# A change to a kernel

A Trainium2 kernel in raw Bass. Each change is traced through the code before it is run; then its result is given, and at the end why.

## The inputs

From the reference program:

~~~python
kernel_name = 'mk_decoder_preln_d2_seqx_r8_3a37de'
~~~

The reference program's inputs, by name, type and shape:

~~~text
x: float32 [4, 256, 256]
ctx_1024: float32 [4, 256, 128]
fside_BxSx2_0: float32 [4, 256, 2]
L0_attn_norm1_w: float32 [256]
L0_attn_in_proj_w: float32 [256, 1288]
L0_attn_conv_w: float32 [768, 4]
L0_attn_conv_b: float32 [768]
L0_attn_dt_bias: float32 [8]
L0_attn_A_log: float32 [8]
L0_attn_D_param: float32 [8]
L0_attn_mixer_norm_w: float32 [512]
L0_attn_out_proj_w: float32 [512, 256]
L0_attn_norm2_w: float32 [256]
L0_attn_gate_w: float32 [256, 704]
L0_attn_up_w: float32 [256, 704]
L0_attn_down_w: float32 [704, 256]
L0_xattn_Wq: float32 [256, 256]
L0_xattn_Wkv: float32 [128, 512]
L0_xattn_Wout: float32 [256, 256]
L0_xattn_bout: float32 [256]
L0_ffn_router_w: float32 [256, 8]
L0_ffn_Wa: float32 [8, 256, 128]
L0_ffn_Wb: float32 [8, 128, 256]
L1_attn_Wq: float32 [256, 256]
L1_attn_Wk: float32 [256, 256]
L1_attn_Wv: float32 [256, 512]
L1_attn_Wq_exp: float32 [8, 32, 192]
L1_attn_Wk_exp: float32 [8, 32, 192]
L1_attn_Wgate: float32 [32, 4]
L1_attn_Wg: float32 [256, 512]
L1_attn_Wo: float32 [512, 256]
L1_xattn_Wq: float32 [128, 128]
L1_xattn_bq: float32 [128]
L1_xattn_Wk: float32 [128, 128]
L1_xattn_bk: float32 [128]
L1_ffn_router_w: float32 [256, 32]
L1_ffn_router_bias: float32 [32]
L1_ffn_w_gate: float32 [32, 256, 128]
L1_ffn_w_up: float32 [32, 256, 128]
L1_ffn_w_down: float32 [32, 128, 256]
L1_ffn_sw_gate: float32 [256, 256]
L1_ffn_sw_up: float32 [256, 256]
L1_ffn_sw_down: float32 [256, 256]
~~~

## The kernel

This version passes the check below. Parts that the changes do not touch are left out, as marked.

~~~python
from contextlib import ExitStack
import concourse.bass as bass
from concourse import mybir
F32 = mybir.dt.float32
BF16 = mybir.dt.bfloat16
ALU = mybir.AluOpType
ACT = mybir.ActivationFunctionType
AX = mybir.AxisListType
P = 128
B, T, D = 4, 256, 256
NT = T // P
KD = D // P
CD = 128
STREAMS = 2
# ... lines 15 to 20 left out
NCH = (DI + 2 * NS) // P
INTER = 704
# ... lines 23 to 28 stand in the diff
VW = AV + 1
RH = 3
ME, MG, MTK, MTG = 32, 8, 8, 4
# ... lines 32 to 36 left out
        self.number, self.count, self.freed, self.bank, self.before, self.final = {}, {}, {}, {}, {}, False
class Keys:
    def __init__(self, s, turn, plan, did, psum):
        self.s, self.turn, self.plan, self.did, self.psum = s, turn, plan, did, psum[s]
        self.taken, self.holder, self.latest = {}, {}, 3
    def take(self, name, banks=(0, 1, 2, 3)):
        after = [n for n in banks if n > self.latest] if self.latest in banks else list(banks)
        b = after[0] if after else banks[0]
        if len(banks) > 1:
            self.latest = b
        before = self.holder.get(b)
        self.holder[b] = name
        self.plan.bank[name] = b
        if before is None:
            return self.psum[:, b, :], None
        return self.psum[:, b, :], self.ready(*self.plan.freed[before]) if self.plan.final else None
    def bank(self, name):
        return self.psum[:, self.plan.bank.get(name, 0), :]
    def step(self, engine, name=None, frees=None):
        n = self.taken[engine] = self.taken.get(engine, 0) + 1
        if name is not None:
            assert self.plan.number.setdefault((engine, name), n) == n, (engine, name)
        if frees is not None:
            self.plan.number[engine, "frees", frees] = n
            self.plan.freed[frees] = (engine, "frees", frees)
        if not self.plan.final:
            self.plan.count[engine] = max(self.plan.count.get(engine, 0), n)
        return self.did[engine][self.s], 1
    def name_last(self, engine, name):
        self.plan.number[engine, name] = self.taken[engine]
    def last(self, engine):
        return self.did[engine][self.s], self.taken[engine]
    def ready(self, engine, *name):
        if not self.plan.final:
            return self.did[engine][self.s], 1
        return self.did[engine][self.s], self.plan.number[(engine, *name)]
def build(nc, plan, io, out):
    with ExitStack() as ctx:
        xall = ctx.enter_context(nc.sbuf_tensor("xall", [P, PAIRS, STREAMS, NT * D], F32))
        ident = ctx.enter_context(nc.sbuf_tensor("ident", [P, P], F32))
        five_blocks(nc, plan, io, xall, ident)
        grouped_experts(nc, io, out, xall, ident)
def five_blocks(nc, plan, io, xall, ident):
    with ExitStack() as ctx:
        def sb(name, shape, dt=F32):
            return ctx.enter_context(nc.sbuf_tensor(name, shape, dt))
        def sem(name):
            return ctx.enter_context(nc.semaphore(name))
# ... lines 85 to 114 left out
        bq = sb("bq", [P, 1])
# ... lines 116 to 132 stand in the diff
            d = {}
            for n, shape in dict(X=[P, NT, D], XN=[P, NT, D], H=[P, NT, D], AT=[P, KD, T], CT=[P, T],
# ... lines 135 to 137 left out
        did = {e: [sem(f"{e}_did{s}") for s in range(STREAMS)] for e in ("tensor", "vector", "scalar", "pool")}
        loaded = [sem(f"loaded{s}") for s in range(STREAMS)]
# ... lines 140 to 145 stand in the diff
        s_pool = sem("pool_consts")
        s_ang = sem("angles")
        s_sin = sem("sines")
        s_half = sem("halved")
        s_exp = sem("negated")
        def view(s, at, shape, dt=F32):
            n = 1
            for m in shape[1:]:
                n *= m
            words = n if dt == F32 else n // 2
            assert at + words <= WORDS, (at, shape)
            v = per[s][0][0:shape[0], at:at + words]
            if dt != F32:
                v = v.bitcast(dt)
            if len(shape) == 3:
                v = v.rearrange("p (a b) -> p a b", b=shape[2])
            if len(shape) == 4:
                v = v.rearrange("p (a b c) -> p a b c", b=shape[2], c=shape[3])
            if len(shape) == 5:
                v = v.rearrange("p (a b c d) -> p a b c d", b=shape[2], c=shape[3], d=shape[4])
            return v
# ... lines 167 to 169 left out
        for s in range(STREAMS):
# ... lines 171 to 199 left out
            b.QS = view(s, 512, [P, NT, D])
# ... lines 201 to 216 stand in the diff
            b.f = [view(s, 1280 + 16 * k, [P, NT, FE]) for k in range(10)]
# ... lines 218 to 220 left out
            b.AV = view(s, 1024, [P, NT, AH, VW])
# ... lines 222 to 224 left out
            b.RW = view(s, 3200, [P, NT, AH, AR])
# ... lines 226 to 244 stand in the diff
            b.TK = view(s, 256, [P, T])
            b.TP = view(s, 512, [P, NT, T])
# ... lines 247 to 255 stand in the diff
        def turn_end(engine, turn):
            for e, n in plan.count.items():
                for s in range(STREAMS):
                    engine.wait_ge(did[e][s], n)
            engine.nop().then_inc(arrived, 1)
        @block.sync
        def _(sp):
# ... lines 263 to 271 left out
            sp.dma_start(posn[:, :, :], io["pos"]).then_inc(w_loaded["small"], 16)
            def load(K, b):
                sp.dma_start(b.X[:, :, :], io["x"][K.s][K.turn]).then_inc(loaded[K.s], 16)
# ... lines 275 to 293 stand in the diff
                w_loaded["mamba"], 16)
# ... lines 295 to 303 left out
            with sp.Fori(0, PAIRS) as turn:
# ... lines 305 to 307 left out
                for stage in (rot_rows, mom_rows):
                    for K, b in zip(K2, bufs):
# ... lines 310 to 316 stand in the diff
        def _(act):
            for n, t, src in (
# ... lines 319 to 388 left out
            def mamba_out(K, b):
# ... lines 390 to 394 left out
                for j in range(2):
                    act.wait_ge(*K.ready("tensor", f"ynT{j}"))
                    for k in (2 * j, 2 * j + 1):
                        nc.scalar.activation(b.YT[:, k, :], K.bank(f"ynT{j}")[:, (k % 2) * T:(k % 2 + 1) * T], ACT.Copy,
                                             scale=mixn[:, k:k + 1]).then_inc(
# ... lines 400 to 406 left out
                for k in range(KD):
                    nc.scalar.activation(b.AT[:, k, :], K.bank("h2T")[:, k * T:(k + 1) * T], ACT.Copy,
                                         scale=norm2[:, k:k + 1]).then_inc(*K.step("scalar", f"h2T{k}", frees="h2T"))
                for j in range(KG):
# ... lines 411 to 414 left out
                    nc.scalar.activation(b.MTH[0:m, j % 2, :], K.bank(f"gu{j}")[0:m, 0:T], ACT.Tanh,
                                         scale=0.5).then_inc(*K.step("scalar", f"thg{j}"))
            def rot_in(K, b):
                turned(K, b, "xT")
                act.wait_ge(*K.ready("pool", "v_pad"))
                act.wait_ge(*K.ready("tensor", "xv"))
# ... lines 421 to 445 stand in the diff
                        rot_values(K, b, p // 4 - 1)
                rot_values(K, b, NPAIR // 4 - 1)
            def rot_out(K, b):
                turned(K, b, "xoF")
            def rot_values(K, b, g):
# ... lines 451 to 453 left out
                nc.scalar.copy(b.OT[g % 2][:, :, :].rearrange("p e t -> p (e t)"), K.bank(("xo", g))).then_inc(
                    *K.step("scalar", ("oT", g), frees=("xo", g)))
            def low_rank(K, b):
# ... lines 457 to 470 left out
            def mom_in(K, b):
# ... lines 472 to 476 left out
                for i in range(NT):
                    act.wait_ge(*K.ready("tensor", f"av{i}"))
                    nc.scalar.copy(b.AV[:, i, :, 0:AV], K.bank(f"av{i}").rearrange("p (h d) -> p h d", d=AV)).then_inc(
# ... lines 480 to 483 left out
                nc.scalar.copy(b.MKT[:, :], K.bank("amT")[0:AH * AR, 0:T]).then_inc(
                    *K.step("scalar", "mask_rows", frees="amT"))
            def mom_project(K, b, h):
                m = RH * AD
# ... lines 488 to 498 stand in the diff
                nc.scalar.copy(b.MB[:, :, :].rearrange("p e t -> p (e t)"), K.bank(("aem", h))[0:m, :]).then_inc(
                    *K.step("scalar", ("masks", h), frees=("aem", h)))
            def mom_heads(K, b):
# ... lines 502 to 533 left out
            def feat(K, b):
# ... lines 535 to 544 left out
                nc.scalar.copy(b.TPT[:, :, :].rearrange("p k t -> p (k t)"), K.bank("tpT")).then_inc(
# ... lines 546 to 549 left out
            act.wait_ge(s_half, 2)
# ... lines 551 to 558 stand in the diff
                act.wait_ge(started, turn + 1)
        @block.tensor
        def _(pe):
            def take(K, name, banks=(0, 1, 2, 3)):
                ps, wait = K.take(name, banks)
                if wait is not None:
                    pe.wait_ge(*wait)
                return ps
            def mm(out, lhsT, rhs, first, last):
                return nc.tensor.matmul(out, lhsT, rhs, start=first, stop=last)
            def turn_tiles(K, name, src, cols=KD, banks=(0, 1, 2, 3), c0=0):
                ps = take(K, name, banks)
                for k in range(cols):
                    for i in range(NT):
                        last = nc.tensor.transpose(ps[:, k * T + i * P:k * T + (i + 1) * P],
                                                   src[:, i, (c0 + k) * P:(c0 + k + 1) * P], ident[:, :])
                last.then_inc(*K.step("tensor", name))
            def mamba_in(K, b):
# ... lines 577 to 635 left out
            def mamba_out(K, b):
# ... lines 637 to 659 left out
                for i in range(NT):
                    for j in range(KG):
                        m = min(P, INTER - j * P)
# ... lines 663 to 668 stand in the diff
                    for i in range(NT):
# ... lines 670 to 676 stand in the diff
                ps = take(K, "xq")
                for i in range(NT):
                    for k in range(KD):
                        last = mm(ps[:, i * D:(i + 1) * D], b.AT[:, k, i * P:(i + 1) * P], w_xq[:, k, :],
# ... lines 681 to 729 stand in the diff
                    K.name_last("tensor", ("xo", g4))
                    pe.wait_ge(*K.ready("scalar", ("oT", g4)))
                    ps = take(K, ("xoT", g4), (0, 1, 2))
                    for e in range(2):
                        for i in range(NT):
                            last = nc.tensor.transpose(ps[:, (2 * e + i) * P:(2 * e + i + 1) * P],
                                                       b.OT[g4 % 2][:, e, i * P:(i + 1) * P], ident[:, :])
                    last.then_inc(*K.step("tensor", ("xoT", g4)))
            def rot_out(K, b):
# ... lines 739 to 747 left out
            def low_rank(K, b):
# ... lines 749 to 804 left out
            def mom_project(K, b, h):
# ... lines 806 to 816 left out
                for rh in range(2):
                    last = mm(ps[0:m, rh * T:(rh + 1) * T], spread[:, 2 * h + rh, :], b.MKT[:, :], True, True)
# ... lines 819 to 832 stand in the diff
                ps = take(K, ("am", h), (0, 1, 2))
                for i in range(NT):
                    last = nc.tensor.transpose(ps[0:AR, i * P:(i + 1) * P], b.AMX[:, i, :], ident[:, :])
                last.then_inc(*K.step("tensor", ("am", h)))
            def mom_heads(K, b):
                for h in range(-1, AH):
                    if h + 1 < AH:
# ... lines 840 to 856 stand in the diff
                        for i in range(NT):
                            pe.wait_ge(*K.ready("scalar", ("aoT", h, AR // 2 - 1)))
                            ps = take(K, ("aoT", h, i), (0, 1, 2))
                            for q in range(AR):
                                last = nc.tensor.transpose(ps[:, q * VW:(q + 1) * VW], b.AOT[:, q, i * P:(i + 1) * P],
                                                           ident[0:VW, 0:VW])
# ... lines 863 to 926 left out
        def _(dve):
# ... lines 928 to 1086 left out
            def rot_in(K, b):
# ... lines 1088 to 1090 left out
                rotate(K, b, "xk", b.KR, "k_turned")
                normalised(K, b, 2)
# ... lines 1093 to 1099 stand in the diff
                                                K.bank(("xs", p, i)).rearrange("p (e t) -> p e t", e=2), AX.X, ALU.max,
                                                ).then_inc(*K.step("vector", frees=("xs", p, i)))
                dve.wait_ge(*K.last("vector"))
                nc.vector.tensor_scalar(b.MX[:, :, :], b.MX[:, :, :], -1.0, None, ALU.mult).then_inc(
                    *K.step("vector", "x_max"))
                dve.wait_ge(*K.ready("tensor", "xm"))
                nc.vector.tensor_copy(b.NMT[:, :], K.bank("xm")[0:XH, 0:T]).then_inc(
# ... lines 1107 to 1113 stand in the diff
                        dve.wait_ge(*K.last("vector"))
                    nc.vector.reciprocal(b.RD[:, :, :], ps[:, :, :, XD]).then_inc(*K.step("vector"))
# ... lines 1116 to 1122 stand in the diff
                    K.name_last("vector", f"x_heads{g4}")
            def add_block(K, b, name, wait=None):
                dve.wait_ge(*K.ready("tensor", name))
                nc.vector.tensor_tensor(b.X[:, :, :].rearrange("p i d -> p (i d)"), K.bank(name),
                                        b.X[:, :, :].rearrange("p i d -> p (i d)"), ALU.add).then_inc(
                                            *K.step("vector", frees=name))
                dve.wait_ge(*K.last("vector"))
            def rot_out(K, b):
                dve.wait_ge(*K.ready("pool", "x_bias"))
                add_block(K, b, "xout")
            def low_rank(K, b):
# ... lines 1134 to 1234 left out
            def mom_project(K, b, h):
                m = RH * AD
                dve.wait_ge(*K.ready("tensor", ("aek", h)))
# ... lines 1238 to 1244 stand in the diff
                    dve.wait_ge(*K.ready("tensor", ("as", h, q)))
                    nc.vector.tensor_reduce(b.AMX[:, :, q:q + 1], K.bank(("as", h, q)).rearrange(
                        "p (i t) -> p i t", i=NT), AX.X, ALU.max).then_inc(*K.step("vector", frees=("as", h, q)))
                dve.wait_ge(*K.last("vector"))
                nc.vector.tensor_scalar(b.AMX[:, :, :], b.AMX[:, :, :], -1.0, None, ALU.mult).then_inc(
                    *K.step("vector", ("a_max", h)))
            def mom_rows_out(K, b, h):
                dve.wait_ge(*K.ready("tensor", ("am", h)))
                nc.vector.tensor_copy(b.ANT[:, :], K.bank(("am", h))[0:AR, 0:T]).then_inc(
# ... lines 1254 to 1264 left out
            def mom_heads(K, b):
# ... lines 1266 to 1318 left out
            for f in range(2):
                nc.vector.tensor_scalar(ang[:, :, f:4:2], posn[:, :, :], [1.0, 0.01][f], None, ALU.mult).then_inc(
                    s_half, 1)
            dve.wait_ge(s_half, 2)
            nc.vector.tensor_scalar(ang[:, :, 4:8], ang[:, :, 0:4], HALF_PI, None, ALU.add).then_inc(s_ang, 1)
            nc.vector.tensor_scalar(cw[:, :, :], cw[:, :, :], 0.5, None, ALU.mult).then_inc(s_half, 1)
# ... lines 1325 to 1333 stand in the diff
            with dve.Fori(0, PAIRS) as turn:
                K2 = keys(turn)
                for stage in (mamba_in, mamba_ssd, mamba_out, rot_in, rot_max, rot_heads, rot_out, low_rank, mom_in,
                              mom_heads, mom_out, feat):
                    for K, b in zip(K2, bufs):
                        stage(K, b)
# ... lines 1340 to 1342 left out
        def _(pool):
            def power(K, out, base, name):
                pool.wait_ge(*K.last("pool"))
                nc.gpsimd.tensor_tensor(out, base, pw[:, :], ALU.pow).then_inc(*K.step("pool", name))
            def inverse_deviation(K, b, q):
                pool.wait_ge(*K.ready("vector", f"stat{q}1"))
                nc.gpsimd.tensor_scalar(b.ve, b.mv[:, :, 1], 1e-5, None, ALU.add).then_inc(*K.step("pool"))
                power(K, b.rstd, b.ve, f"rstd{q}")
            def mamba_in(K, b):
                inverse_deviation(K, b, 1)
# ... lines 1353 to 1361 left out
            def mamba_ssd(K, b):
# ... lines 1363 to 1379 left out
            def mamba_out(K, b):
# ... lines 1381 to 1386 left out
                nc.gpsimd.tensor_tensor(b.X[:, :, :], b.X[:, :, :], b.H1[:, :, :], ALU.add).then_inc(
                    *K.step("pool", "x_h1"))
            def rot_in(K, b):
                pool.wait_ge(*K.ready("tensor", "down"))
                nc.gpsimd.memset(b.V1[:, :, :, :].rearrange("p i h d -> p (i h) d")[:, :, XD:XD + 1], 1.0).then_inc(
                    *K.step("pool"))
# ... lines 1393 to 1398 stand in the diff
                                        bout[:, :].unsqueeze(1).broadcast_to([P, NT, D]), ALU.add).then_inc(
                                            *K.step("pool", "x_bias"))
            def low_rank(K, b):
# ... lines 1402 to 1404 left out
                pool.wait_ge(*K.last("pool"))
# ... lines 1406 to 1423 stand in the diff
            nc.gpsimd.memset(w_al[:, :, :], 0.0).then_inc(s_fill, 1)
            pool.wait_ge(s_c, n + 1)
            nc.gpsimd.affine_select(out=ident[:, :], in_=ident[:, :], compare_op=ALU.not_equal, fill=1.0, base=0,
                                    pattern=[[-1, P]], channel_multiplier=1).then_inc(s_const, 1)
            nc.gpsimd.affine_select(out=le[:, :], in_=le[:, :], compare_op=ALU.is_ge, fill=0.0, base=0,
                                    pattern=[[1, P]], channel_multiplier=-1).then_inc(s_c, 1)
            nc.gpsimd.affine_select(out=gt[:, :], in_=gt[:, :], compare_op=ALU.is_gt, fill=0.0, base=0,
                                    pattern=[[-1, P]], channel_multiplier=1).then_inc(s_const, 1)
            nc.gpsimd.affine_select(out=below[:, :, :], in_=below[:, :, :], compare_op=ALU.is_gt, fill=0.0, base=0,
                                    pattern=[[1, 4], [-1, 4]], channel_multiplier=0).then_inc(s_const, 1)
# ... lines 1434 to 1444 stand in the diff
                K2 = keys(turn)
                for stage in (mamba_in, mamba_ssd, mamba_out, rot_in, rot_out, low_rank, mom_in, mom_heads, feat):
                    for K, b in zip(K2, bufs):
                        stage(K, b)
                turn_end(pool, turn)
                pool.wait_ge(started, turn + 1)
def grouped_experts(nc, io, out, xall, ident):
    TT = B * NT
# ... lines 1453 to 1456 left out
    with ExitStack() as ctx:
        def sb(name, shape, dt=F32):
            return ctx.enter_context(nc.sbuf_tensor(name, shape, dt))
        def sem(name):
            return ctx.enter_context(nc.semaphore(name))
        X = xall[:, :, :, :].rearrange("p a b (i d) -> p (a b i) d", d=D)
        XN = sb("g_xn", [P, TT, D])
# ... lines 1464 to 1481 left out
        g4 = [sb(f"g_g{n}", [P, TT * MG]) for n in range(6)]
# ... lines 1483 to 1773 left out
~~~

## The check

Each version is built for the chip and then run in the instruction-level simulator with its race detector on. The run must end, and the outputs must be finite and agree with the reference within bounds. A version can fail by a data race, a semaphore race, a deadlock, NaN or inf, wrong values, a read of memory that it has not written, or a refusal by the build. The simulator fills memory that was never written with NaN and refuses most reads of bytes that still belong to an earlier tile.

## Change 1, to the kernel above

~~~diff
--- before.py
+++ after.py
@@ -23,6 +23,10 @@
 KG = -(-INTER // P)
 XH, XD = 32, 8
 NPAIR = XH // 2
+HT = 12
+XT3 = -(-XH // HT)
+SHIFT = 96
+QSLOTS = 4
 FE = 8
 AH, AD, AR, AS = 8, 32, 6, 2
 AV = 64
@@ -116,17 +120,14 @@
         bk = sb("bk", [P, 1])
         le = sb("le", [P, P])
         gt = sb("gt", [P, P])
-        ones = sb("ones", [P, P], BF16)
-        head4 = sb("head4", [P, 4])
-        head16 = sb("head16", [P, 4, 4])
+        head12 = sb("head12", [SHIFT, HT])
+        mem3 = sb("mem3", [SHIFT, RH])
         below = sb("below", [P, 4, 4])
         spread = sb("spread", [AH * AR, AH * 2, RH * AD], BF16)
         sincos = sb("sincos", [P, PAIRS, STREAMS, NT * 8])
-        ang = sb("ang", [P, B * NT, 8])
-        posn = sb("posn", [P, B * NT, 2])
         pw = sb("pw", [P, 2])
         psum = [ctx.enter_context(nc.psum_tensor(f"psum{s}", [P, 4, 512], F32)) for s in range(STREAMS)]
-        WORDS = 11776
+        WORDS = 12840
         per = []
         for s in range(STREAMS):
             a = sb(f"arena{s}", [P, WORDS])
@@ -140,6 +141,7 @@
         arrived = sem("turn_ended")
         started = sem("turn_started")
         rowed = [sem(f"rowed{s}") for s in range(STREAMS)]
+        slot_rows = [[sem(f"slot_rows{s}{k}") for k in range(QSLOTS)] for s in range(STREAMS)]
         w_loaded = {n: sem(f"w_{n}") for n in ("small", "mamba", "rot", "fexp", "mom", "feat")}
         s_const = sem("constants")
         s_fill = sem("filled_consts")
@@ -201,16 +203,16 @@
             b.KR = view(s, 1024, [P, NT, D])
             b.QR = view(s, 1536, [P, NT, D])
             b.V1 = view(s, 2048, [P, NT, XH, 32])
-            b.KT = view(s, 4096, [P, 2, T])
-            b.QB = view(s, 4608, [P, 2, T], BF16)
-            b.QBLK = view(s, 4864, [P, 2, 4, T])
-            b.KBLK = view(s, 6912, [P, 2, 4, T], BF16)
-            b.MX = view(s, 7936, [P, NT, XH])
-            b.NMT = view(s, 8000, [XH, T], BF16)
-            b.NMR = view(s, 8128, [P, 2, 4, T], BF16)
-            b.PT = [view(s, 9152 + 1024 * k, [P, NT, 2, T]) for k in range(2)]
+            b.KT = view(s, 4096, [SHIFT + 1, XT3, T])
+            b.QT = view(s, 4864, [SHIFT, XT3, T])
+            b.KTB = view(s, 5632, [SHIFT, XT3, T], BF16)
+            b.QMB = [view(s, 6016 + 256 * k, [SHIFT, 2, T], BF16) for k in range(2)]
+            b.MX = view(s, 6528, [P, NT, XH])
+            b.NMT = view(s, 6592, [XH, T])
+            b.QM = [view(s, 6848 + 512 * k, [SHIFT + 1, 2, T]) for k in range(QSLOTS)]
+            b.PT = [view(s, 8896 + 1024 * k, [P, NT, 2, T]) for k in range(3)]
             b.OT = [view(s, 1024 + 512 * k, [P, 2, T]) for k in range(2)]
-            b.RD = view(s, 11200, [P, 4, 4])
+            b.RD = view(s, 11968, [P, 4, 4])
             b.O = view(s, 0, [P, NT, D])
             b.FH = [view(s, 512 * k, [P, 2, T]) for k in range(2)]
             b.SQF = view(s, 1024, [P, D])
@@ -226,19 +228,18 @@
             b.MK = view(s, 3296, [P, NT, AH, AR])
             b.MKT = view(s, 3392, [AH * AR, T], BF16)
             b.AO = view(s, 3520, [P, NT, AH * AV])
-            b.QE = [view(s, 4544 + 512 * k, [RH * AD, 2, T]) for k in range(2)]
-            b.KE = [view(s, 5568 + 512 * k, [RH * AD, 2, T]) for k in range(2)]
-            b.QEB = [view(s, 6592 + 256 * k, [RH * AD, 2, T], BF16) for k in range(2)]
-            b.KEB = [view(s, 7104 + 256 * k, [RH * AD, 2, T], BF16) for k in range(2)]
-            b.MB = view(s, 7616, [RH * AD, 2, T])
-            b.VM = [view(s, 8128 + 520 * k, [P, NT, 4, VW]) for k in range(2)]
-            b.ANR = [view(s, 9168 + 256 * k, [P, 2, T], BF16) for k in range(2)]
-            b.ANT = view(s, 2064, [AR, T], BF16)
-            b.AMX = view(s, 2192, [P, NT, AR])
-            b.CO = view(s, 2204, [P, AR])
-            b.TMP = view(s, 2212, [P, AR, AV])
-            b.APT = [view(s, 9680 + 512 * k, [P, NT, T]) for k in range(1)] + [view(s, 2600, [P, NT, T])]
-            b.AOT = view(s, 10192, [VW, AR, T])
+            b.QE = [view(s, 4544 + 1536 * k, [SHIFT + 1, 2, RH, T]) for k in range(2)]
+            b.KE = [view(s, 7616 + 512 * k, [SHIFT + 1, 2, T]) for k in range(2)]
+            b.QEB = view(s, 8640, [SHIFT, 2, RH, T], BF16)
+            b.KEB = view(s, 9408, [SHIFT, 2, T], BF16)
+            b.VM = [view(s, 9664 + 520 * k, [P, NT, 4, VW]) for k in range(2)]
+            b.APT = [b.XN, view(s, 10704, [P, NT, T])]
+            b.AOT = view(s, 11216, [VW, AR, T])
+            b.MB = b.H[0:SHIFT, :, :]
+            b.ANT = view(s, 2064, [AR, T])
+            b.AMX = view(s, 2320, [P, NT, AR])
+            b.CO = view(s, 2332, [P, AR])
+            b.TMP = view(s, 2338, [P, AR, AV])
             b.AG = view(s, 4544, [P, NT, AH * AV])
             b.AYT = view(s, 5568, [P, AH * AV // P, T])
             b.TQ = view(s, 0, [P, T])
@@ -247,9 +248,10 @@
             b.TPT = view(s, 1024, [P, NT, T])
             b.ts = [view(s, 1536 + 2 * k, [P, NT]) for k in range(4)]
             bufs.append(b)
+        ang = view(0, 0, [P, B * NT, 8])
+        posn = view(0, 64, [P, B * NT, 2])
         block = ctx.enter_context(nc.Block())
-        ROWS_ROT, ROWS_MOM = 8 * 16, AR * 16
-        CONSTS = 5
+        CONSTS = 6
         N_SMALL, N_MAMBA, N_ROT, N_FEXP, N_MOM, N_FEAT = 10, 6, 3, 3, 15, 2
         def keys(turn):
             return [Keys(s, turn, plan, did, psum) for s in range(STREAMS)]
@@ -275,19 +277,16 @@
                 sp.dma_start(b.CT[:, :], io["ctx"][K.s][K.turn]).then_inc(loaded[K.s], 16)
             def rot_rows(K, b):
                 sp.wait_ge(*K.ready("vector", "xnm"))
-                for hf in range(2):
-                    for g in range(4):
-                        r = 16 * hf + 4 * g
-                        sp.dma_start(b.NMR[32 * g:32 * g + 1, hf, :, :],
-                                     b.NMT[r:r + 4, :]).then_inc(rowed[K.s], 16)
+                for p in range(NPAIR):
+                    if p >= QSLOTS:
+                        sp.wait_ge(*K.ready("tensor", ("xt", p - QSLOTS, NT - 1)))
+                    sp.dma_start(b.QM[p % QSLOTS][SHIFT:SHIFT + 1, :, :], b.NMT[2 * p:2 * p + 2, :]).then_inc(
+                        slot_rows[K.s][p % QSLOTS], 16)
             def mom_rows(K, b):
                 for h in range(AH):
                     sp.wait_ge(*K.ready("vector", f"anm{h}"))
-                    for g in range(3):
-                        for rh in range(2):
-                            r = 3 * rh + g
-                            sp.dma_start(b.ANR[h % 2][32 * g:32 * g + 1, rh, :],
-                                         b.ANT[r:r + 1, :]).then_inc(rowed[K.s], 16)
+                    sp.dma_start(b.QE[h % 2][SHIFT:SHIFT + 1, :, :, :].rearrange("p a g t -> p (a g) t"),
+                                 b.ANT[:, :]).then_inc(rowed[K.s], 16)
             sp.dma_start(w_in[:, :, :], io["L0_attn_in_proj_w"].rearrange("(k p) n -> p k n", p=P)).then_inc(
                 w_loaded["mamba"], 16)
             sp.dma_start(w_mo[:, :, :], io["L0_attn_out_proj_w"].rearrange("(k p) n -> p k n", p=P)).then_inc(
@@ -310,7 +309,8 @@
                         stage(K, b)
                 turn_end(sp, turn)
                 sp.wait_ge(arrived, 5)
-                for c in [c for e in did.values() for c in e] + loaded + rowed + [arrived]:
+                for c in [c for e in did.values() for c in e] + loaded + rowed + [c for s in slot_rows for c in s] + [
+                        arrived]:
                     sp.sem_clear(c)
                 sp.nop().then_inc(started, 1)
         @block.scalar
@@ -421,25 +421,43 @@
                 for i in range(NT):
                     nc.scalar.copy(b.V1[:, i, :, 0:XD], K.bank("xv")[:, i * D:(i + 1) * D].rearrange(
                         "p (h d) -> p h d", d=XD)).then_inc(*K.step("scalar", f"v{i}", frees="xv"))
-                act.wait_ge(*K.ready("tensor", "xkT"))
-                kt = K.bank("xkT").rearrange("p (f t) -> p f t", f=2)
-                nc.scalar.copy(b.KT[:, :, :], kt).then_inc(*K.step("scalar", "kT"))
-                for a in range(4):
-                    nc.scalar.activation(b.KBLK[:, :, a, :], kt, ACT.Copy, scale=head4[:, a:a + 1]).then_inc(
-                        *K.step("scalar", f"k_heads{a}", frees="xkT"))
-                act.wait_ge(*K.ready("tensor", "xqT"))
-                qt = K.bank("xqT").rearrange("p (f t) -> p f t", f=2)
-                nc.scalar.copy(b.QB[:, :, :], qt).then_inc(*K.step("scalar", "q_low"))
-                for a in range(4):
-                    nc.scalar.activation(b.QBLK[:, :, a, :], qt, ACT.Copy, scale=head4[:, a:a + 1]).then_inc(
-                        *K.step("scalar", f"q_heads{a}", frees="xqT"))
-            def rot_heads(K, b):
+                for n, t in (("xkT", b.KT), ("xqT", b.QT)):
+                    for c in range(2):
+                        act.wait_ge(*K.ready("tensor", f"{n}{c}"))
+                        if c == 0:
+                            nc.scalar.copy(t[0:SHIFT, 0:2, :].rearrange("p f t -> p (f t)"),
+                                           K.bank(f"{n}0")[0:SHIFT, :]).then_inc(
+                                               *K.step("scalar", f"{n}0", frees=f"{n}0"))
+                        else:
+                            m = D - 2 * SHIFT
+                            nc.scalar.copy(t[0:m, 2, :], K.bank(f"{n}1")[0:m, 0:T]).then_inc(
+                                *K.step("scalar", f"{n}1", frees=f"{n}1"))
+            def masked_pair(K, b, p, out, name):
+                for e in range(2):
+                    h = 2 * p + e
+                    nc.scalar.activation(out[0:SHIFT, e, :], b.QT[:, h // HT, :], ACT.Copy,
+                                         scale=head12[:, h % HT:h % HT + 1]).then_inc(
+                                             *K.step("scalar", (name, p) if e else None))
+            def rot_max(K, b):
+                act.wait_ge(*K.last("scalar"))
+                act.wait_ge(*K.ready("pool", "k_pad"))
                 for p in range(NPAIR):
                     if p >= 2:
-                        act.wait_ge(*K.ready("tensor", ("weighed", p - 2)))
+                        act.wait_ge(*K.ready("tensor", ("xs", p - 2)))
+                    masked_pair(K, b, p, b.QMB[p % 2], "q_low")
+            def rot_heads(K, b):
+                for p in range(QSLOTS - 1):
+                    masked_pair(K, b, p, b.QM[p], "q_masked")
+                for p in range(NPAIR):
+                    if p + QSLOTS - 1 < NPAIR:
+                        if p >= 1:
+                            act.wait_ge(*K.ready("tensor", ("xt", p - 1, NT - 1)))
+                        masked_pair(K, b, p + QSLOTS - 1, b.QM[(p + QSLOTS - 1) % QSLOTS], "q_masked")
+                    if p >= 3:
+                        act.wait_ge(*K.ready("tensor", ("weighed", p - 3)))
                     for k in range(NT):
                         act.wait_ge(*K.ready("tensor", ("xt", p, k)))
-                        nc.scalar.activation(b.PT[p % 2][:, k, :, :].rearrange("p e t -> p (e t)"),
+                        nc.scalar.activation(b.PT[p % 3][:, k, :, :].rearrange("p e t -> p (e t)"),
                                              K.bank(("xt", p, k)), ACT.Exp, scale=XD ** -0.5).then_inc(
                                                  *K.step("scalar", ("weights", p, k), frees=("xt", p, k)))
                     if p >= 4 and p % 4 == 0:
@@ -488,11 +506,10 @@
                 act.wait_ge(*K.ready("tensor", ("aeq", h)))
                 if h >= 2:
                     act.wait_ge(*K.ready("tensor", ("at", h - 2, AR - 1)))
-                src = K.bank(("aeq", h))[0:m, :]
-                nc.scalar.copy(b.QE[h % 2][:, :, :].rearrange("p e t -> p (e t)"), src).then_inc(
-                    *K.step("scalar", ("qe", h)))
-                nc.scalar.copy(b.QEB[h % 2][:, :, :].rearrange("p e t -> p (e t)"), src).then_inc(
-                    *K.step("scalar", ("qe_low", h), frees=("aeq", h)))
+                for g in range(RH):
+                    nc.scalar.activation(b.QE[h % 2][0:m, :, g, :], K.bank(("aeq", h))[0:m, :].rearrange(
+                        "p (e t) -> p e t", e=2), ACT.Copy, scale=mem3[:, g:g + 1]).then_inc(
+                            *K.step("scalar", ("qe", h) if g == RH - 1 else None, frees=("aeq", h)))
                 act.wait_ge(*K.ready("tensor", ("aem", h)))
                 if h >= 1:
                     act.wait_ge(*K.ready("vector", ("ke", h - 1)))
@@ -551,8 +568,8 @@
             act.wait_ge(s_const, CONSTS)
             with act.Fori(0, PAIRS) as turn:
                 K2 = keys(turn)
-                for stage in (mamba_in, mamba_ssd, mamba_out, rot_in, rot_heads, rot_out, low_rank, mom_in,
-                              mom_heads, mom_out, feat):
+                for stage in (mamba_in, mamba_ssd, mamba_out, rot_in, rot_max, rot_heads, rot_out,
+                              low_rank, mom_in, mom_heads, mom_out, feat):
                     for K, b in zip(K2, bufs):
                         stage(K, b)
                 turn_end(act, turn)
@@ -663,6 +680,16 @@
                         last = mm(ps[:, i * D:(i + 1) * D], b.MA[0:m, j, i * P:(i + 1) * P], w_down[0:m, j, :],
                                   j == 0, j == KG - 1)
                 last.then_inc(*K.step("tensor", "down"))
+            def turn_heads(K, name, src):
+                for c in range(2):
+                    ps = take(K, f"{name}{c}")
+                    for n in range(2 if c == 0 else 1):
+                        c0 = (2 * c + n) * SHIFT
+                        m = min(SHIFT, D - c0)
+                        for i in range(NT):
+                            last = nc.tensor.transpose(ps[0:m, n * T + i * P:n * T + (i + 1) * P],
+                                                       src[:, i, c0:c0 + m], ident[:, :])
+                    last.then_inc(*K.step("tensor", f"{name}{c}"))
             def rot_in(K, b):
                 for n, c in (("xk", 0), ("xv", D)):
                     ps = take(K, n)
@@ -670,7 +697,7 @@
                         last = mm(ps[:, i * D:(i + 1) * D], b.CT[:, i * P:(i + 1) * P], w_xkv[:, c:c + D], True, True)
                     last.then_inc(*K.step("tensor", n))
                 pe.wait_ge(*K.ready("vector", "k_turned"))
-                turn_tiles(K, "xkT", b.KR)
+                turn_heads(K, "xkT", b.KR)
                 pe.wait_ge(*K.ready("vector", "xn21"))
                 turn_tiles(K, "xT", b.XN)
                 pe.wait_ge(*K.ready("scalar", "xT"))
@@ -681,49 +708,45 @@
                                   k == 0, k == KD - 1)
                 last.then_inc(*K.step("tensor", "xq"))
                 pe.wait_ge(*K.ready("vector", "q_turned"))
-                turn_tiles(K, "xqT", b.QR)
-            def pair(p):
-                return p // 8, p % 4, 2 * (p // 4 % 2)
+                turn_heads(K, "xqT", b.QR)
             def rot_max(K, b):
-                pe.wait_ge(*K.ready("scalar", "k_heads3"))
-                pe.wait_ge(*K.ready("scalar", "q_low"))
+                pe.wait_ge(*K.ready("pool", "k_low"))
                 for p in range(NPAIR):
-                    hf, g, a = pair(p)
-                    r = slice(32 * g, 32 * g + 32)
+                    pe.wait_ge(*K.ready("scalar", ("q_low", p)))
                     for i in range(NT):
                         ps = take(K, ("xs", p, i), (0, 1, 2))
-                        mm(ps, b.QB[r, hf, i * P:(i + 1) * P], b.KBLK[r, hf, a:a + 2, :].rearrange("p a t -> p (a t)"),
-                           True, True).then_inc(*K.step("tensor", ("xs", p, i)))
+                        for e in range(2):
+                            last = mm(ps[:, e * T:(e + 1) * T], b.QMB[p % 2][:, e, i * P:(i + 1) * P],
+                                      b.KTB[:, (2 * p + e) // HT, :], True, True)
+                        last.then_inc(*K.step("tensor", ("xs", p, i)))
+                    K.name_last("tensor", ("xs", p))
                 pe.wait_ge(*K.ready("vector", "x_max"))
                 ps = take(K, "xm", (0, 1, 2))
                 for i in range(NT):
                     last = nc.tensor.transpose(ps[0:XH, i * P:(i + 1) * P], b.MX[:, i, :], ident[:, :])
                 last.then_inc(*K.step("tensor", "xm"))
             def rot_heads(K, b):
-                pe.wait_ge(*K.ready("scalar", "q_heads3"))
-                pe.wait_ge(rowed[K.s], ROWS_ROT)
                 for p in range(NPAIR + 1):
                     if p < NPAIR:
-                        hf, g, a = pair(p)
-                        r = slice(32 * g, 32 * g + 32)
+                        pe.wait_ge(*K.ready("scalar", ("q_masked", p)))
+                        pe.wait_ge(slot_rows[K.s][p % QSLOTS], 16 * (p // QSLOTS + 1))
                         for k in range(NT):
                             ps = take(K, ("xt", p, k), (0, 1, 2))
-                            mm(ps, ones[32 * g:32 * g + 1, :],
-                               b.NMR[32 * g:32 * g + 1, hf, a:a + 2, :].rearrange("p a t -> p (a t)"), True, False)
-                            mm(ps, b.KT[r, hf, k * P:(k + 1) * P], b.QBLK[r, hf, a:a + 2, :].rearrange(
-                                "p a t -> p (a t)"), False, True).then_inc(*K.step("tensor", ("xt", p, k)))
+                            mm(ps, b.KT[:, 2 * p // HT, k * P:(k + 1) * P],
+                               b.QM[p % QSLOTS][:, :, :].rearrange("p e t -> p (e t)"), True, True).then_inc(
+                                   *K.step("tensor", ("xt", p, k)))
                     if p >= 1:
                         weigh(K, b, p - 1)
             def weigh(K, b, p):
-                hf, g, a = pair(p)
+                g = p % 4
                 if p % 4 == 0:
                     take(K, ("xo", p // 4), (3,))
                 ps = K.bank(("xo", p // 4))
                 pe.wait_ge(*K.ready("scalar", ("weights", p, 1)))
                 for e in range(2):
                     for k in range(NT):
-                        last = mm(ps[32 * g:32 * g + 32, e * T:(e + 1) * T], b.V1[:, k, 16 * hf + 4 * g + a + e, :],
-                                  b.PT[p % 2][:, k, e, :], k == 0, k == NT - 1)
+                        last = mm(ps[32 * g:32 * g + 32, e * T:(e + 1) * T], b.V1[:, k, 2 * p + e, :],
+                                  b.PT[p % 3][:, k, e, :], k == 0, k == NT - 1)
                 last.then_inc(*K.step("tensor", ("weighed", p)))
                 if p % 4 == 3:
                     g4 = p // 4
@@ -819,14 +842,12 @@
                 last.then_inc(*K.step("tensor", ("aem", h)))
             def mom_max(K, b, h):
                 pe.wait_ge(*K.ready("pool", ("ke_low", h)))
-                pe.wait_ge(*K.ready("scalar", ("qe_low", h)))
                 for q in range(AR):
-                    rh, g = q // 3, q % 3
-                    r = slice(32 * g, 32 * g + 32)
+                    rh, g = q // RH, q % RH
                     ps = take(K, ("as", h, q), (0, 1, 2))
                     for i in range(NT):
-                        last = mm(ps[:, i * T:(i + 1) * T], b.QEB[h % 2][r, rh, i * P:(i + 1) * P],
-                                  b.KEB[h % 2][r, rh, :], True, True)
+                        last = mm(ps[:, i * T:(i + 1) * T], b.QEB[:, rh, g, i * P:(i + 1) * P],
+                                  b.KEB[:, rh, :], True, True)
                     last.then_inc(*K.step("tensor", ("as", h, q)))
             def mom_turn_max(K, b, h):
                 pe.wait_ge(*K.ready("vector", ("a_max", h)))
@@ -840,17 +861,14 @@
                         mom_project(K, b, h + 1)
                         mom_max(K, b, h + 1)
                     if h >= 0:
-                        pe.wait_ge(rowed[K.s], ROWS_ROT + ROWS_MOM * (h + 1))
+                        pe.wait_ge(rowed[K.s], 16 * (h + 1))
                         for q in range(AR + 1):
                             if q < AR:
-                                rh, g = q // 3, q % 3
-                                r = slice(32 * g, 32 * g + 32)
+                                rh, g = q // RH, q % RH
                                 ps = take(K, ("at", h, q), (0, 1, 2))
                                 for k in range(NT):
-                                    mm(ps[:, k * T:(k + 1) * T], ones[32 * g:32 * g + 1, :],
-                                       b.ANR[h % 2][32 * g:32 * g + 1, rh, :], True, False)
-                                    last = mm(ps[:, k * T:(k + 1) * T], b.KE[h % 2][r, rh, k * P:(k + 1) * P],
-                                              b.QE[h % 2][r, rh, :], False, True)
+                                    last = mm(ps[:, k * T:(k + 1) * T], b.KE[h % 2][:, rh, k * P:(k + 1) * P],
+                                              b.QE[h % 2][:, rh, g, :], True, True)
                                 last.then_inc(*K.step("tensor", ("at", h, q)))
                             if q >= 1:
                                 mom_weigh(K, b, h, q - 1)
@@ -1093,7 +1111,7 @@
                 rotate(K, b, "xq", b.QR, "q_turned")
             def rot_max(K, b):
                 for p in range(NPAIR):
-                    h0 = 16 * (p // 8) + 4 * (p % 4) + 2 * (p // 4 % 2)
+                    h0 = 2 * p
                     for i in range(NT):
                         dve.wait_ge(*K.ready("tensor", ("xs", p, i)))
                         nc.vector.tensor_reduce(b.MX[:, i, h0:h0 + 2],
@@ -1107,7 +1125,6 @@
                     *K.step("vector", "xnm", frees="xm"))
             def rot_heads(K, b):
                 for g4 in range(NPAIR // 4):
-                    hf, a = g4 // 2, 2 * (g4 % 2)
                     dve.wait_ge(*K.ready("tensor", ("xoT", g4)))
                     ps = K.bank(("xoT", g4)).rearrange("p (n c d) -> p n c d", n=4, d=32)
                     if g4:
@@ -1116,7 +1133,7 @@
                     dve.wait_ge(*K.last("vector"))
                     for e in range(2):
                         for i in range(NT):
-                            o = b.O[:, i, :].rearrange("p (h d) -> p h d", d=XD)[:, 16 * hf + a + e:16 * hf + 16:4, :]
+                            o = b.O[:, i, :].rearrange("p (h d) -> p h d", d=XD)[:, 8 * g4 + e:8 * g4 + 8:2, :]
                             nc.vector.tensor_tensor(o, ps[:, 2 * e + i, :, 0:XD],
                                                     b.RD[:, 2 * e + i, :].unsqueeze(2).broadcast_to([P, 4, XD]),
                                                     ALU.mult).then_inc(*K.step("vector", frees=("xoT", g4)))
@@ -1238,7 +1255,7 @@
                 dve.wait_ge(*K.ready("scalar", ("masks", h)))
                 if h >= 2:
                     dve.wait_ge(*K.ready("tensor", ("at", h - 2, AR - 1)))
-                nc.vector.tensor_tensor(b.KE[h % 2][:, :, :].rearrange("p e t -> p (e t)"), K.bank(("aek", h))[0:m, :],
+                nc.vector.tensor_tensor(b.KE[h % 2][0:m, :, :].rearrange("p e t -> p (e t)"), K.bank(("aek", h))[0:m, :],
                                         b.MB[:, :, :].rearrange("p e t -> p (e t)"), ALU.mult).then_inc(
                                             *K.step("vector", ("ke", h), frees=("aek", h)))
                 for q in range(AR):
@@ -1325,9 +1342,6 @@
             nc.vector.tensor_scalar(cb[:, :], cb[:, :], 0.5, None, ALU.mult).then_inc(s_half, 1)
             dve.wait_ge(s_exp, 1)
             nc.vector.tensor_scalar(aneg[:, :], aneg[:, :], -1.0, None, ALU.mult).then_inc(s_half, 1)
-            dve.wait_ge(s_fill, 2)
-            nc.vector.tensor_reduce(head4[:, :], head16[:, :, :].rearrange("p g a -> p a g"), AX.X, ALU.add).then_inc(
-                s_const, 1)
             dve.wait_ge(s_half, 5)
             dve.wait_ge(s_const, CONSTS)
             dve.wait_ge(s_sin, 1)
@@ -1393,6 +1407,13 @@
                 nc.gpsimd.memset(b.V1[:, :, :, :].rearrange("p i h d -> p (i h) d")[:, :, XD + 1:32], 0.0).then_inc(
                     *K.step("pool", "v_pad"))
                 inverse_deviation(K, b, 2)
+                m = D - 2 * SHIFT
+                nc.gpsimd.memset(b.QT[m:SHIFT, 2, :], 0.0).then_inc(*K.step("pool"))
+                nc.gpsimd.memset(b.KT[m:SHIFT, 2, :], 0.0).then_inc(*K.step("pool"))
+                nc.gpsimd.memset(b.KT[SHIFT:SHIFT + 1, :, :], 1.0).then_inc(*K.step("pool", "k_pad"))
+                pool.wait_ge(*K.ready("scalar", "xkT1"))
+                pool.wait_ge(*K.last("pool"))
+                nc.gpsimd.tensor_copy(b.KTB[:, :, :], b.KT[0:SHIFT, :, :]).then_inc(*K.step("pool", "k_low"))
             def rot_out(K, b):
                 pool.wait_ge(*K.ready("vector", "xn21"))
                 nc.gpsimd.tensor_tensor(b.X[:, :, :], b.X[:, :, :],
@@ -1406,18 +1427,22 @@
                 nc.gpsimd.tensor_scalar(b.rs, b.rs, 1e12, None, ALU.min).then_inc(*K.step("pool", "f_inverse"))
             def mom_in(K, b):
                 inverse_deviation(K, b, 4)
+                for k in range(2):
+                    nc.gpsimd.memset(b.KE[k][SHIFT:SHIFT + 1, :, :], 1.0).then_inc(*K.step("pool"))
             def mom_heads(K, b):
                 for h in range(AH):
                     pool.wait_ge(*K.ready("vector", ("ke", h)))
-                    if h >= 2:
-                        pool.wait_ge(*K.ready("tensor", ("as", h - 2, AR - 1)))
-                    nc.gpsimd.tensor_copy(b.KEB[h % 2][:, :, :], b.KE[h % 2][:, :, :]).then_inc(
-                        *K.step("pool", ("ke_low", h)))
+                    pool.wait_ge(*K.ready("scalar", ("qe", h)))
+                    if h >= 1:
+                        pool.wait_ge(*K.ready("tensor", ("as", h - 1, AR - 1)))
+                    nc.gpsimd.tensor_copy(b.KEB[:, :, :], b.KE[h % 2][0:SHIFT, :, :]).then_inc(*K.step("pool"))
+                    nc.gpsimd.tensor_copy(b.QEB[:, :, :, :].rearrange("p a g t -> p (a g t)"),
+                                          b.QE[h % 2][0:SHIFT, :, :, :].rearrange("p a g t -> p (a g t)")).then_inc(
+                                              *K.step("pool", ("ke_low", h)))
             def feat(K, b):
                 inverse_deviation(K, b, 5)
-            s_c = s_pool
-            n = 0
-            for t, v in ((ident, 0.0), (le, 1.0), (gt, 1.0), (ones, 1.0), (head16, 1.0), (below, 1.0), (pw, -0.5)):
+            s_c, n = s_pool, 0
+            for t, v in ((ident, 0.0), (le, 1.0), (gt, 1.0), (head12, 1.0), (mem3, 1.0), (below, 1.0), (pw, -0.5)):
                 nc.gpsimd.memset(t[tuple(slice(None) for _ in t.shape)], v).then_inc(s_c, 1)
                 n += 1
             nc.gpsimd.memset(spread[:, :, :], 0.0).then_inc(s_c, 1)
@@ -1434,11 +1459,13 @@
             nc.gpsimd.affine_select(out=spread[:, :, :], in_=spread[:, :, :], compare_op=ALU.not_equal, fill=1.0,
                                     base=0, pattern=[[-3, 2 * AH], [-1, RH], [0, AD]],
                                     channel_multiplier=1).then_inc(s_const, 1)
-            nc.gpsimd.affine_select(out=head16[:, :, :], in_=head16[:, :, :], compare_op=ALU.is_ge, fill=0.0, base=0,
-                                    pattern=[[-32, 4], [-8, 4]], channel_multiplier=1).then_inc(s_c, 1)
-            pool.wait_ge(s_c, n + 3)
-            nc.gpsimd.affine_select(out=head16[:, :, :], in_=head16[:, :, :], compare_op=ALU.is_ge, fill=0.0, base=7,
-                                    pattern=[[32, 4], [8, 4]], channel_multiplier=-1).then_inc(s_fill, 1)
+            for t, m, c in ((head12, XD, HT), (mem3, AD, RH)):
+                nc.gpsimd.affine_select(out=t[:, :], in_=t[:, :], compare_op=ALU.is_ge, fill=0.0, base=0,
+                                        pattern=[[-m, c]], channel_multiplier=1).then_inc(s_c, 1)
+            pool.wait_ge(s_c, n + 4)
+            for t, m, c in ((head12, XD, HT), (mem3, AD, RH)):
+                nc.gpsimd.affine_select(out=t[:, :], in_=t[:, :], compare_op=ALU.is_ge, fill=0.0, base=m - 1,
+                                        pattern=[[m, c]], channel_multiplier=-1).then_inc(s_const, 1)
             pool.wait_ge(w_loaded["small"], 16 * N_SMALL)
             pool.wait_ge(s_const, CONSTS)
             with pool.Fori(0, PAIRS) as turn:
~~~

### Trace

1. Hunks in order.
- Constants HT=12, XT3=3, SHIFT=96, QSLOTS=4.
- `head12`, `mem3` replace `ones`, `head4`, `head16`; WORDS 12840.
- New semaphores `slot_rows`.
- Rot views KT, QT, KTB, QMB, MX, NMT (now fp32), QM[4], PT[3], RD.
- Mom views QE, KE, QEB, KEB, VM, APT (slot 0 is XN), AOT, MB (inside H), ANT fp32, AMX, CO, TMP.
- `ang`, `posn` move into arena0; CONSTS 6.
- SP: row DMAs into partition 96 of QM and QE; clears of `slot_rows`.
- ACT: KT/QT copies, `masked_pair`, `rot_max`, `rot_heads`, masked QE, stage list.
- PE: `turn_heads`, new score matmuls, `weigh` indices, mom matmuls.
- DVE: `h0`, `o` slice, KE slice, `head4` reduce removed.
- Pool: pad memsets, KTB/KEB/QEB copies, mask construction.

2. Layout in words. KT 4096–4864, QT to 5632, KTB to 6016, QMB to 6528, MX to 6592, NMT to 6848, QM to 8896, PT to 11968, RD to 11984. Mom: QE 4544–7616, KE to 8640, QEB to 9408, KEB to 9664, VM to 10704, APT[1] to 11216, AOT to 12752. ANT 2064–2320 starts where AV (1024+1040) ends; TMP ends at 2722. All under 12840, no overlap inside a stage. The arenas grow by 8512 bytes per partition; the other allocations are left out, so the total cannot be formed.

3. CONSTS. Increments of `s_const`: ident, gt, below, spread, head12, mem3 = 6. For `s_c`: seven memsets plus spread give n+1 = 8; `le` gives 9; the two first selects give 11 = n+4 with n = 7 as printed, in step with the old n+3. The counts agree. `head12[p, j]` keeps p−8j ≥ 0 and 7−p+8j ≥ 0, one head of 8 rows. The removed block takes DVE's `wait_ge(s_fill, 2)` with it, and `s_fill` loses the head16 increment; other waiters on `s_fill` are in lines left out.

4. Pool pad memsets in `rot_in`: `b.QT[64:96, 2, :]`, `b.KT[64:96, 2, :]`, `b.KT[96:97]`. Start partitions 64 and 96. ACT writes chunk 2 only on `t[0:m]` with m = 64, so the writes are disjoint. Words 4096–5632 held mamba data; Pool has passed `pool.wait_ge(*K.ready("tensor", "down"))` before them. The KTB copy follows `ready("scalar","xkT1")` and `K.last("pool")`. Both producers are waited for.

5. ACT `rot_max`. `act.wait_ge(*K.last("scalar"))` covers the QT copies, `k_pad` covers the QT pad, as the Pool counter counts the earlier memsets. p=0,1 write QMB[0], QMB[1] freely; p=2 waits ("xs",0), named after the last tile's matmul; p=15 waits ("xs",13). PE waits ("q_low",p), the e=1 step, whose count includes e=0. The slot reuse is closed by the ("xs", p−2) wait.

6. QM slots. ACT writes partitions 0–95, the DMA partition 96. SP: p=4 waits ("xt",0,1) before rewriting slot 0. ACT: p=0 writes slot 3 for pair 3, fresh; p=1 waits ("xt",0,1) and writes slot 0 for pair 4; p=12 writes slot 3 for pair 15 after ("xt",11,1). PE waits `slot_rows[p%4] >= 16*(p//4+1)`: one DMA in flight per semaphore, as the next one waits on PE's use. Is there a cycle with the stage order? SP runs rot_rows for stream 0, then 1; PE runs rot_heads in the same order; "xnm" of stream 1 comes in rot_max, earlier. No cycle forms. PT[p%3] rewrite waits ("weighed",p−3). 2p//12 equals (2p+1)//12, so a pair shares its KT chunk; V1 head 2p+e, MX column 2p and `o` heads 8g4+e+2c agree with partition group c = p%4.

7. QM bytes before the first ACT write. Words 6848–8896 were mamba space; ACT has waited on ("xs",13), later than PE's "down". The DMA follows "xnm". Nothing new appears here.

8. Mom: QE[h%2] partition 96 DMA waits `anm{h}`, which follows PE's ("am",h). For h=2 the old reader is ("at",0,·); PE issues ("am",2) later, in trip h=1, and the Trainium skill's "TensorE: Matmul & The Clock Gate" states that matmuls complete in program order. `rowed` now counts only these: 16·(h+1), up to 128. The `rowed` counts have changed meaning: the old totals were ROWS_ROT + ROWS_MOM·(h+1), and both names are deleted, so any other use would have appeared in the diff. None does, so ANT reuse rests on PE's wait for `rowed` preceding ("am",h+1) in the unseen position of `mom_turn_max`.

9. Pool `mom_in`: `memset(b.KE[k][96:97], 1.0)` writes words 7616–8640 of partition 96, which were QM slots 1–3 in rot. Readers there: PE "xt" matmuls; writer: SP's DMA. Pool has passed `ready("vector","stat41")`, after DVE's `add_block` on "xout", after all "xt". Who orders the memset before PE's read of `b.KE[h%2][:, rh, ...]`? PE waits ("ke_low",h), a later Pool count. The chain holds through the counter.

10. QEB/KEB single slot. Pool for h=1 waits ("as",0,5) before overwriting; PE waits ("ke_low",h), the second copy. QE rewrite at h=2 by ACT waits ("at",0,5), after ("as",0), after Pool's copy of QE[0]. Closed by that chain.

11. `b.MB = b.H[0:96]`: H is [P,2,256], contiguous, the rearrange is legal. The first write ("masks",0) needs every earlier reader of H finished; PE's "aem" follows the mom_in projections, but any uses of H in low_rank, mom_in and mom_out would be in lines left out. `b.APT[0] = b.XN`: ACT's exp writes it after ("at",0,0), after PE's transposes of XN in mom_in. Whether XN or H carries data needed after mom_heads is not printed.

12. `ang` at words 0–64, `posn` at 64–80 of arena0 (B·NT = 8). `posn` is written by the "small" DMA; `ang[:, :, 0:4]` then `4:8` are written by DVE; ACT reads them and raises `s_sin`. In the loop, the first writer of arena0 words 0–80 must come after. DVE waits `s_sin`; ACT's own sine reads precede its loop, and its first loop writes follow waits on PE, which follows DVE's normalised output, hence `s_sin`. Pool's early writes in `mamba_in` begin with `ready("vector","stat11")`, also after `s_sin`. Lines 1353–1361 follow that wait in Pool's order. The DMA loads go to X and CT, separate names. The chain closes at `dve.wait_ge(s_sin, 1)`.

13. PSUM. `turn_heads` takes two banks each; bank c=0 is written on partitions 0–95, all 512 columns, read as `[0:SHIFT, :]`; c=1 on 0–63, columns 0–255, read the same. Each has one freeing step. The "aeq" bank is freed by the third activation, the last number stored. The fp32 matmuls use 97 partitions from partition 0, both operands alike, N=512 or 256, each with start set on disjoint columns and no accumulation across.

14. Values. Score = k·(masked q) + 1·(−max); the max comes from bf16 operands, and its shift cancels in the softmax ratio. Pad rows are zero on both sides, so no NaN·0 arises. In QE, ANT row r = 3rh+g lands at `(a g)` index r. `mem3` selects 32 rows per g.

15. Weighing. No printed line leaves a fault open. The riskiest new access is the QM slot rewrite by both ACT and DMA, closed by the ("xt", p−4, NT−1) waits on both engines. Residual risks lie in unseen parts: SBUF room after 8.5 KB of growth, a remaining waiter on `s_fill` at 2, and the H/XN aliases. The forecast is a pass.

Verdict before the run: it passes the check (chance of passing: 66 in 100).

### Result

The version failed with a data race.

~~~text
RaceCondition: Serialization hazard (Pool instruction with Q7 core 4 writing SBUF partitions 64-79 then Pool instruction with Q7 core 0 writing SBUF partitions 64-79): the earlier instruction is Pool instruction #62 and engine Pool is only synchronized with Pool instructions through #61 when the current instruction issues; two Q7 cores both reading, or both writing, the same 16 SBUF partitions at the same time can corrupt data and hang the Pool engine (seen on trn2 hardware). Make the Pool engine wait for the earlier instruction's completion before it issues the current one.
Earlier instruction:
I-5973 :  PL TensorTensor wait:S[pool_did0]>=20 out=[dt.float32@small0_set+18:[[256, 128], [1, 2]]] in=[dt.float32@small0_set+16:[[256, 128], [1, 2]], dt.float32@pw_set:[[2, 128], [1, 2]]] op=AluOpType.pow  update:S[pool_did0]++1
Current instruction:
I-5974 :  PL Memset out=[dt.float32@arena0_set+827136:[[12840, 32], [1, 256]]] mode=Const constant=0  update:S[pool_did0]++1
~~~

## Trying a fix

The earlier instruction is the `pow` of `inverse_deviation(K, b, 2)`: 128 partitions, so Q7 core 4 writes 64-79. Its wait, `pool_did0` >= 20, covers only #61. The current one is `memset(b.QT[m:SHIFT, 2, :], 0.0)`: offset 827136 = 64·12840 + 4864 + 512, 32 partitions. Cores count from the operand's start, so core 0 writes 64-79, and no wait separates them. That added line set the fault off. `mom_in` repeats it at partition 96: core 6 of its `pow` against core 0 of the `KE` memset, and stream 0's memsets against core 6 of stream 1's `inverse_deviation`. A repair needs completion waits where the numbering changes: one before `QT`, and one on either side of the `KE` memsets. `rot_in` already waits after its memsets.

~~~diff
--- before.py
+++ after.py
@@ -1409,4 +1409,5 @@
                 inverse_deviation(K, b, 2)
                 m = D - 2 * SHIFT
+                pool.wait_ge(*K.last("pool"))
                 nc.gpsimd.memset(b.QT[m:SHIFT, 2, :], 0.0).then_inc(*K.step("pool"))
                 nc.gpsimd.memset(b.KT[m:SHIFT, 2, :], 0.0).then_inc(*K.step("pool"))
@@ -1428,6 +1429,8 @@
             def mom_in(K, b):
                 inverse_deviation(K, b, 4)
+                pool.wait_ge(*K.last("pool"))
                 for k in range(2):
                     nc.gpsimd.memset(b.KE[k][SHIFT:SHIFT + 1, :, :], 1.0).then_inc(*K.step("pool"))
+                pool.wait_ge(*K.last("pool"))
             def mom_heads(K, b):
                 for h in range(AH):
~~~

Each wait names the latest Pool count of its own stream, which needs only work already issued, so no deadlock or changed count follows. Pool instructions issued earlier for the other stream are finished too, since each core works in order. Within each memset group core 0 or 1 keeps its own partitions. The remaining risk is a second fault hidden by the first, likeliest in the reuse of `H` and `XN` in the mom stage, whose other uses are left out. Chance of passing: 74 in 100.

The patched version passed the check.

The run confirms that the added waits remove the reported pair and that nothing behind it failed, the reuse of `H` and `XN` included; the patched version was not run on a chip. The patch cures the fault. It adds order around these memsets and gives up no part of the change. The two waits in `mom_in` were not tested alone, and stream 1's trailing one may be more than needed.

## Why change 1 failed

The deciding rule comes from the message: two Q7 cores must not both read, or both write, the same 16 SBUF partitions at once, whatever the tensors. The Trainium skill's "GPSIMD Engine Reference" states that consecutive Pool instructions are no barrier between cores. Before the change, the printed Pool instructions after `power` started at partition 0, so no second core met those partitions. Harm on a chip rests on the message.

The trace in hindsight. Step 4 went wrong. It noted "Start partitions 64 and 96", compared the memsets with ACT's writes ("so the writes are disjoint") and with the mamba data, and closed on "Both producers are waited for". It never looked at the neighbour on Pool. The unchecked assumption was that disjoint bytes make two Pool instructions safe back to back. The code showed a 128-partition Pool write directly followed by one starting at partition 64, and the skill's warning about unsynchronised Q7 cores was reason to test that pair.

Step 9 left the same gap at the `b.KE[k]` memsets: it followed their order to PE's read, not to the Pool instructions on either side. Step 15 was therefore false in "No printed line leaves a fault open". Its residual risks, SBUF room, a waiter on `s_fill` and the `H`/`XN` aliases, raised no failure in the run of the patched version. The layout sums of step 2 and the counts of step 3 recount correctly.

To carry over. When a change leaves two Pool compute instructions, across streams too, with no completion wait between them and with operands that start at different partitions, count the Q7 cores from each operand's start. Where two different cores would both read, or both write, the same 16 partitions, the later instruction must wait for the earlier one's completion. Disjoint bytes do not clear such a pair.
